# A change to a kernel

A Trainium2 kernel in raw Bass. Each change is traced through the code before it is run; then its result is given, and at the end why.

## The inputs

From the reference program:

~~~python
kernel_name = 'mk_seq_postln_d2_jaxref_r8_6058c7'
~~~

The reference program's inputs, by name, type and shape:

~~~text
L0_attn_resid: float32 [2, 2048, 128]
L0_attn_norm_w: float32 [128]
L0_attn_skip_w: float32 [256, 128]
L0_attn_in_w: float32 [256, 128]
L0_attn_conv_w: float32 [256, 1, 4]
L0_attn_conv_b: float32 [256]
L0_attn_Wd1: float32 [64, 256]
L0_attn_Wd2_w: float32 [256, 64]
L0_attn_Wd2_b: float32 [256]
L0_attn_WB: float32 [16, 256]
L0_attn_WC: float32 [16, 256]
L0_attn_A_log: float32 [256, 16]
L0_attn_W_D: float32 [256]
L0_attn_out_w: float32 [128, 256]
L0_ffn_weight: float32 [128, 128]
L0_ffn_bias: float32 [128]
L0_ffn_delta_w: float32 [128, 4]
L0_ffn_delta_act: float32 [1]
L1_attn_ln_gamma: float32 [128]
L1_attn_ln_beta: float32 [128]
L1_attn_Wq: float32 [128, 1024]
L1_attn_Wk: float32 [128, 1024]
L1_attn_Wv: float32 [128, 1024]
L1_attn_Wo: float32 [1024, 128]
L1_ffn_router_w: float32 [128, 8]
L1_ffn_router_b: float32 [8]
L1_ffn_sw1: float32 [128, 256]
L1_ffn_sb1: float32 [256]
L1_ffn_sw2: float32 [256, 128]
L1_ffn_sb2: float32 [128]
L1_ffn_rw1: float32 [8, 128, 256]
L1_ffn_rb1: float32 [8, 256]
L1_ffn_rw2: float32 [8, 256, 128]
L1_ffn_rb2: float32 [8, 128]
~~~

## The kernel

This version passes the check below. Parts that the changes do not touch are left out, as marked.

~~~python
from contextlib import ExitStack
import numpy as np
import concourse.bass as bass
from concourse import mybir
F32 = mybir.dt.float32
F32R = mybir.dt.float32r
BF16 = mybir.dt.bfloat16
U32 = mybir.dt.uint32
ALU = mybir.AluOpType
ACT = mybir.ActivationFunctionType
X_AXIS = mybir.AxisListType.X
P = 128
BANK = 512
BATCH, SEQ, D = 2, 2048, 128
TILES = SEQ // P
CHUNKS = SEQ // BANK
TPC = BANK // P
E, N, DDELTA, TAPS = 256, 16, 64, 4
EH = E // P
SCAN = 1024
SCANS = SEQ // SCAN
SLOTS = 2
# ... lines 23 to 27 left out
EXPERTS, HID = 8, 256
HH = HID // P
# ... lines 30 to 33 left out
def spread(ap, *dims):
    out = ap
    for _ in dims:
        out = out.unsqueeze(len(out.shape))
    return out.to_broadcast(list(ap.shape) + list(dims))
# ... lines 39 to 55 stand in the diff
    def __init__(self, engine, sem):
        self.engine, self.sem, self.n = engine, sem, 0
    def mark(self, ins):
        self.n += 1
        ins.then_inc(self.sem, 1)
    def wait(self):
        self.engine.wait_ge(self.sem, self.n)
# ... lines 63 to 94 left out
def square_act(nc, act, x, tmp, centred, squared, turn):
    act.wait_ge(centred, turn)
    nc.scalar.activation(tmp, x, ACT.Square).then_inc(squared, 1)
# ... lines 98 to 105 left out
def fp4_quantise(nc, st, x, blocks, amax, pow2, scale, gain, xs, pw, q, width=QBLOCK, scaled=None):
# ... lines 107 to 121 left out
def build(nc, ins, out):
    x_mid = [nc.dram_tensor(f"x_mid_{i}", (BATCH, SEQ, D), F32, kind="Internal").ap() for i in range(2)]
    with Phase(nc) as ph:
        ident = ph.sbuf("ident", [P, P])
        ident_bf = ph.sbuf("ident_bf", [P, P], BF16)
# ... lines 127 to 133 stand in the diff
                nc.gpsimd.memset(ones[:], 1.0).then_inc(made, 1)
                nc.gpsimd.memset(ident[:], 0.0).then_inc(made, 1)
                nc.gpsimd.memset(exponent[:], -0.5).then_inc(made, 1)
                pool.wait_ge(made, 3)
                nc.gpsimd.affine_select(out=ident[:], in_=ident[:], compare_op=ALU.not_equal, fill=1.0,
                                        base=0, pattern=[[-1, P]], channel_multiplier=1).then_inc(made, 1)
            @block.vector
            def _(dve):
                dve.wait_ge(made, 4)
                nc.vector.tensor_copy(ident_bf[:], ident[:]).then_inc(copied, 1)
# ... lines 144 to 151 stand in the diff
    return x[bass.ds(b, 1), c * BANK:(c + 1) * BANK, :].rearrange("a (t p) d -> p (a t) d", p=P)
def phase1(nc, ins, x_out, ident, ident_bf, ones, exponent, psum):
    with Phase(nc) as ph:
# ... lines 155 to 181 left out
        with Phase(nc) as su, nc.Block() as block:
# ... lines 183 to 185 left out
            step, w_quantised, w_turned = (su.sem(s) for s in ("step", "w_quantised", "w_turned"))
            loads = [
# ... lines 188 to 203 left out
            def _(sp):
                for dst, src in loads[0::2]:
                    sp.dma_start(dst, src).then_inc(weights, 16)
            @block.gpsimd
            def _(pool):
                nc.gpsimd.memset(pick_f[:], 0.0).then_inc(memset, 1)
                pool.wait_ge(memset, 1)
                for r in range(2):
                    nc.gpsimd.affine_select(out=pick_f[:], in_=pick_f[:], compare_op=ALU.not_equal, fill=1.0,
                                            base=-2 * N * r, pattern=[[-1, 2 * N], [0, P]],
                                            channel_multiplier=1).then_inc(picked, 1)
                    pool.wait_ge(picked, r + 1)
            @block.scalar
            def _(act):
                for dst, src in loads[1::2]:
                    act.dma_start(dst, src).then_inc(weights, 16)
                act.wait_ge(weights, 16 * len(loads))
                st = Steps(act, act_done)
                st.link(nc.scalar.activation(decay[:], decay[:], ACT.Exp))
                for d, g in ((delta_w, gain_w), (delta_act, gain_act)):
                    st.link(nc.scalar.activation(g[:], d[:], ACT.Tanh, scale=4.0))
                    st.link(nc.scalar.activation(g[:], g[:], ACT.Exp, scale=0.5 * LN2))
                act.wait_ge(picked, 2)
                st.link(nc.scalar.copy(pick[:], pick_f[:]))
# ... lines 228 to 249 left out
            def _(pe):
                pe.wait_ge(w_quantised, 1)
                nc.tensor.transpose(psum[:, 0:D], qw[:, 0, :], ident[:]).then_inc(w_turned, 1)
        nc.all_engine_barrier(sems_to_clear=sem_range(su.sems))
        resid = ph.sbuf("resid", [P, TILES, D])
        work = ph.sbuf("work", [P, TILES, D])
# ... lines 256 to 262 left out
        bc_rows = nc.dram_tensor("bc_rows", (2 * N, SEQ), F32, kind="Internal").ap()
# ... lines 264 to 267 left out
def mixer_inputs(nc, ph, ins, b, m):
    resid, work, xnT, xcT, gate, delta, dx, bc = (m[k] for k in "resid work xnT xcT gate delta dx bc".split())
    in_wT, taps, tap_wT, skip_wT, bcd_wT, d2_wT = (m[k] for k in "in_wT taps tap_wT skip_wT bcd_wT d2_wT".split())
    conv_b, d2_b, norm_w, stat, psum, ident, bc_rows = (m[k] for k in "conv_b d2_b norm_w stat psum ident bc_rows".split())
    PIECE = 2 * BANK
# ... lines 273 to 275 left out
    with Phase(nc) as su, nc.Block() as block:
# ... lines 277 to 279 left out
        loaded, step, var_ready, rstd_rough, normed, turned, xn_ready = (
# ... lines 281 to 289 left out
        def _(sp):
            for c in range(CHUNKS):
                sp.dma_start(resid[:, c * TPC:(c + 1) * TPC, :], tokens(ins["resid"], b, c)).then_inc(loaded, 16)
            sp.wait_ge(rows_done, CHUNKS)
            sp.dma_start(bc_rows, rows[:]).then_inc(rows_stored, 16)
            sp.wait_ge(rows_stored, 16)
        @block.gpsimd
        def _(pool):
            nc.gpsimd.memset(xnT[:, 0:TAPS - 1], 0.0).then_inc(xn_ready, 1)
# ... lines 299 to 427 left out
    nc.all_engine_barrier(sems_to_clear=sem_range(su.sems))
def by_pool(i, h):
    return h == 1 and i % 2 == 1
def mixer_scan(nc, m):
    xcT, gate, delta, dx, bc, carry, decay, w_d, pick, psum, ident, bc_rows, work, xnT = (
        m[k] for k in "xcT gate delta dx bc carry decay w_d pick psum ident bc_rows work xnT".split())
# ... lines 434 to 436 left out
    with Phase(nc) as su:
# ... lines 438 to 450 left out
        items = [(s, n) for s in range(SCANS) for n in range(N)]
# ... lines 452 to 454 left out
        with nc.Block() as block:
            @block.sync
            def _(sp):
                for i in range(len(items)):
                    if by_pool(i, 1):
                        k = pooled(i)
                        if k >= SLOTS:
                            sp.wait_ge(fed_by_pool, k - SLOTS + 1)
                        sp.dma_start(b_sb[:, k % SLOTS, :], row(i, 0)).then_inc(b_loaded[k % SLOTS], 16)
                    if i >= C_SLOTS:
                        sp.wait_ge(seen_ready, i - C_SLOTS + 1)
                    sp.dma_start(c_sb[:, i % C_SLOTS, :], row(i, 1)).then_inc(c_loaded[i % C_SLOTS], 16)
# ... lines 467 to 500 left out
            def _(act):
                for i, (s, n) in enumerate(items):
                    cols = slice(s * SCAN, (s + 1) * SCAN)
                    for h in range(EH):
# ... lines 505 to 507 left out
                        else:
                            if i >= SLOTS:
                                act.wait_ge(scanned[h], i - SLOTS + 1)
                            dst = a_bar[:, i % SLOTS, h, :]
                        nc.scalar.activation(dst, delta[:, h, cols], ACT.Exp,
                                             scale=decay[:, h, n:n + 1]).then_inc(a_ready[h], 1)
# ... lines 514 to 520 left out
            def _(dve):
# ... lines 522 to 546 left out
                def finish(s):
                    cols = slice(s * SCAN, (s + 1) * SCAN)
# ... lines 549 to 592 left out
        nc.all_engine_barrier(sems_to_clear=sem_range(su.sems))
def mixer_output(nc, x_out, b, m):
    resid, work, dx, out_wT, stat, gain_act, ffn_parts, ffn_bias, psum, ident_bf, six, two = (
        m[k] for k in "resid work dx out_wT stat gain_act ffn_parts ffn_bias psum ident_bf six two".split())
    with Phase(nc) as su:
# ... lines 598 to 602 left out
        projected, step, act_step, var_ready, rstd_rough, factors, normed, normed_act = (
            su.sem(s) for s in "projected step act_step var_ready rstd_rough factors normed normed_act".split())
        quantised, turned, turned_sb, multiplied, stored, scaled, biased = (
# ... lines 606 to 608 left out
        with nc.Block() as block:
# ... lines 610 to 629 left out
            def _(dve):
                st = Steps(dve, step)
                flat = lambda ap: ap.rearrange("p t d -> p (t d)")
                for c in range(CHUNKS):
                    dve.wait_ge(projected, TPC * (c + 1))
                    cols = slice(c * BANK, (c + 1) * BANK)
# ... lines 636 to 651 left out
                for c in range(CHUNKS):
                    dve.wait_ge(multiplied, TPC * (c + 1))
                    cols = slice(c * BANK, (c + 1) * BANK)
# ... lines 655 to 658 left out
            def _(pool):
                pool.wait_ge(scaled, 1)
                nc.gpsimd.tensor_tensor(resid[:], resid[:], ffn_bias[:].unsqueeze(1).to_broadcast([P, TILES, D]),
                                        ALU.add).then_inc(biased, 1)
            @block.sync
            def _(sp):
                for c in range(CHUNKS):
                    sp.wait_ge(normed, HALF + (c + 1) * TPC // 2)
                    sp.wait_ge(normed_act, HALF + (c + 1) * TPC // 2)
                    sp.dma_start(tokens(x_out, b, c), resid[:, c * TPC:(c + 1) * TPC, :]).then_inc(stored, 16)
                sp.wait_ge(stored, 16 * CHUNKS)
            @block.scalar
            def _(act):
                nc.scalar.preload_act_table_set(EXP_LN)
                st = Steps(act, act_step)
# ... lines 674 to 680 stand in the diff
        stat = ph.sbuf("stat2", [P, 4, TILES])
        six = ph.sbuf("six2", [P, TILES, 6])
        two = ph.sbuf("two2", [P, TILES, 2])
# ... lines 684 to 686 left out
        w_o = ph.sbuf("w_o", [P, 2, D])
# ... lines 688 to 693 left out
        row_ones = ph.sbuf("row_ones", [P, P], F32R)
        quarters = ph.sbuf("quarters", [P, 2, 2, PAIR_MAXES])
        o_raw = ph.sbuf("o_raw", [P, BANK])
# ... lines 697 to 712 stand in the diff
                    st.link(nc.vector.memset(zero_one[:, 0:1], 0.0))
                    st.link(nc.vector.memset(zero_one[:, 1:2], 1.0))
                    for i in range(2):
                        nc.vector.tensor_copy(row_shift[:, i, :], zero_one[:, 0:1].to_broadcast([P, BANK])).then_inc(filled, 1)
                    nc.vector.tensor_copy(row_ones[:], zero_one[:, 0:1].to_broadcast([P, P])).then_inc(filled, 1)
                    dve.wait_ge(filled, 3)
                    for h in range(2):
                        nc.vector.tensor_copy(row_ones[64 * h:64 * h + 2, :],
# ... lines 721 to 735 stand in the diff
        with nc.Block() as block:
            @block.sync
            def _(sp):
                for c in range(CHUNKS):
                    sp.dma_start(xa[:, c * TPC:(c + 1) * TPC, :], tokens(x_in, b, c)).then_inc(loaded, 16)
                for pair in range(2):
                    for i, w in enumerate(("Wq", "Wk", "Wv")):
                        sp.dma_start(w_qkv[:, pair, i, :], ins[w][:, pair * P:(pair + 1) * P]).then_inc(weights, 16)
                    sp.dma_start(w_o[:, pair, :], ins["Wo"][pair * P:(pair + 1) * P, :]).then_inc(weights, 16)
                sp.wait_ge(weights, 128)
            @block.vector
            def _(dve):
                st = Steps(dve, step)
                dve.wait_ge(loaded, 16 * CHUNKS)
                gather_dve(nc, st, xa, six, 0, TILES)
                layer_norm_dve(nc, dve, st, xa, TILES, six, two, stat, var_ready, rstd_rough, factors, 1, normed)
                for c in range(CHUNKS):
                    dve.wait_ge(turned, c + 1)
                    nc.vector.tensor_scalar(xaT[:, c * BANK:(c + 1) * BANK], banks(psum, c), gamma[:, 0:1], beta[:, 0:1],
                                            ALU.mult, ALU.add).then_inc(turned_sb, 1)
                dve.wait_ge(turned_sb, CHUNKS)
            @block.scalar
            def _(act):
                nc.scalar.preload_act_table_set(EXP_LN)
                layer_norm_act(nc, act, Steps(act, act_step), xa, TILES, stat, var_ready, rstd_rough, factors, 1, normed_act)
            @block.tensor
            def _(pe):
                for c in range(CHUNKS):
                    pe.wait_ge(normed, (c + 1) * TPC // 2)
                    pe.wait_ge(normed_act, (c + 1) * TPC // 2)
                    for j in range(TPC):
                        last = nc.tensor.transpose(psum[:, c * BANK + j * P:c * BANK + (j + 1) * P], xa[:, c * TPC + j, :], ident[:])
                    last.then_inc(turned, 1)
        nc.all_engine_barrier(sems_to_clear=sem_range(su.sems))
KT = TILES
LIVE = 8
PAIR_MAXES = TPC * CHUNKS
AHEAD = 6
# ... lines 774 to 785 left out
        last = nc.tensor.matmul(max_banks[:, piece(h)], q[hi(h), c * BANK + j * P:c * BANK + (j + 1) * P],
                                k[hi(h), piece(quarter)], start=True, stop=True)
# ... lines 788 to 802 left out
def project(nc, dst, w, xaT, i):
    c = i % CHUNKS
    if i < 2 * CHUNKS:
        return nc.tensor.matmul(dst, w[:, 1 - i // CHUNKS, :], xaT[:, piece(c)], start=True, stop=True)
    for j in range(TPC):
        last = nc.tensor.matmul(dst[:, j * P:(j + 1) * P], xaT[:, (c * TPC + j) * P:(c * TPC + j + 1) * P], w[:, 2, :],
                                start=True, stop=True)
    return last
# ... lines 811 to 820 stand in the diff
         shift_psum, shift_read) = (su.sem(s) for s in (
            "step proj_psum rounded raw_ready rest_done_v rest_done_g v_read max_psum max_read shift_ready "
            "shift_psum shift_read").split())
        BY_V = CHUNKS
        steps = [(0, n) for n in range(PAIR_MAXES)] + [(1, n) for n in range(AHEAD)]
        AFTER = {2 * j + 1: j + CHUNKS + 1 for j in range(2 * CHUNKS - 1)}
        max_banks = lambda s: banks(psum, 4 + 2 * (s % 2), 2)
# ... lines 828 to 833 stand in the diff
                    old = i - 4
                    if 0 <= old < BY_V:
# ... lines 836 to 841 left out
                for s, (c, n) in enumerate(steps):
# ... lines 843 to 852 left out
            def _(pool):
                for i in range(BY_V, 2 * CHUNKS):
                    pool.wait_ge(rounded, i + 1)
                    pool.wait_ge(raw_ready, i - BY_V + 1)
                    rest_part(nc.gpsimd, raw[:, i - BY_V, :], qm, qr, i).then_inc(rest_done_g, 1)
                pool.wait_ge(rest_done_g, 2 * CHUNKS - BY_V)
            @block.scalar
            def _(act):
# ... lines 861 to 871 left out
                for h in range(2):
                    at = 64 * h
                    nc.scalar.copy(row_shift[at:at + 2, 0, :], psum[at:at + 2, 0:BANK]).then_inc(shift_read, 1)
# ... lines 875 to 878 left out
            def _(dve):
# ... lines 880 to 884 left out
                for s, (c, n) in enumerate(steps):
                    dve.wait_ge(max_psum, s + 1)
                    read_max(nc, quarters[:, c % 2], max_banks(s), n).then_inc(max_read, 1)
                    if s == PAIR_MAXES - 1:
                        dve.wait_ge(max_read, PAIR_MAXES)
# ... lines 890 to 896 stand in the diff
    o_raw, den_g, rec = (m[k] for k in "o_raw den_g rec".split())
    GC = PAIRS * CHUNKS
    units = [(g, kt) for g in range(GC) for kt in range(KT)]
    uses = []
    for u, (g, kt) in enumerate(units):
# ... lines 902 to 908 left out
        elif what is not None and g + CHUNKS < GC:
            uses.append((what, g, u))
    at_unit = {u: k for k, (what, g, u) in enumerate(uses)}
# ... lines 912 to 918 stand in the diff
        (weights, out_weight, step, max_psum, max_read, shift_ready, shift_read, s_psum, p_ready, pv_done, added_g,
         o_copied, rec_rough, rec_step, rec_ready, o_ready, rounded, bank7_full, bank7_free) = (
            su.sem(s) for s in (
                "weights out_weight step max_psum max_read shift_ready shift_read s_psum p_ready pv_done added_g "
                "o_copied rec_rough rec_step rec_ready o_ready rounded bank7_full bank7_free").split())
# ... lines 924 to 930 left out
        with nc.Block() as block:
            @block.sync
            def _(sp):
                for pair in range(PAIRS - 2):
                    to, cols = pair % 2, slice((pair + 2) * P, (pair + 3) * P)
                    if pair:
                        sp.wait_ge(bank7_full, use_of[2, CHUNKS * pair - 1] + 1)
                    for i, w in enumerate(("Wq", "Wk", "Wv")):
                        sp.dma_start(w_qkv[:, to, i, :], ins[w][:, cols]).then_inc(weights, 16)
                    sp.wait_ge(weights, 48 * (pair + 1))
                    sp.wait_ge(bank7_full, use_of["out", CHUNKS * pair + CHUNKS - 1] + 1)
                    sp.dma_start(w_o[:, to, :], ins["Wo"][cols, :]).then_inc(out_weight, 16)
                    sp.wait_ge(out_weight, 16 * (pair + 1))
            @block.tensor
            def _(pe):
# ... lines 946 to 954 left out
                def scores(u):
# ... lines 956 to 961 left out
                    keys, cols = slice(kt * P, (kt + 1) * P), piece(g % CHUNKS)
                    terms = [(km[:, keys], qm[:, cols]), (km[:, keys], qr[:, cols]), (kr[:, keys], qm[:, cols]),
# ... lines 964 to 1062 left out
            def _(pool):
                n = 0
                for u, (g, kt) in enumerate(units):
# ... lines 1066 to 1068 left out
                    src = flat(p[:, u % LIVE])
                    pool.wait_ge(p_ready, u + 1)
                    if kt == 1:
                        if g >= 2:
                            pool.wait_ge(bank7_full, use_of["den", g - 2] + 1)
                        first = flat(p[:, (u - 1) % LIVE])
                    else:
                        pool.wait_ge(added_g, n)
                        first = sums
# ... lines 1078 to 1081 left out
            def _(dve):
# ... lines 1083 to 1100 left out
                def add_outputs(k):
                    what, g, _ = uses[k]
                    cols = piece(g % CHUNKS)
# ... lines 1104 to 1128 left out
                        normalise(uses[at_unit[u - 4]][1])
                dve.wait_ge(bank7_free, len(uses))
        nc.all_engine_barrier(sems_to_clear=sem_range(su.sems))
# ... lines 1132 to 1138 stand in the diff
        den_psum, rec_rough, o_ready, out_psum, added = (
            su.sem(s) for s in "den_psum rec_rough o_ready out_psum added".split())
        den_bank, out_bank = banks(psum, 6), banks(psum, 7)
        with nc.Block() as block:
            @block.sync
            def _(sp):
                for c in range(CHUNKS):
                    sp.dma_start(x_tok[:, c * TPC:(c + 1) * TPC, :], tokens(x_in, b, c)).then_inc(loaded, 16)
                for c in range(CHUNKS):
                    sp.wait_ge(normed, (c + 1) * TPC // 2)
                    sp.wait_ge(normed_act, (c + 1) * TPC // 2)
                    sp.dma_start(tokens(x_out, b, c), x_tok[:, c * TPC:(c + 1) * TPC, :]).then_inc(stored, 16)
                sp.wait_ge(stored, 16 * CHUNKS)
# ... lines 1152 to 1166 left out
            def _(dve):
# ... lines 1168 to 1176 left out
                dve.wait_ge(loaded, 16 * CHUNKS)
                for c in range(CHUNKS):
                    dve.wait_ge(turned, c + 1)
                    cols = slice(c * BANK, (c + 1) * BANK)
# ... lines 1181 to 1184 left out
            def _(act):
                nc.scalar.preload_act_table_set(EXP_LN)
                st = Steps(act, act_step)
                act.wait_ge(den_psum, 1)
                st.link(nc.scalar.activation(rec[:], den_bank, ACT.Ln))
# ... lines 1190 to 1240 stand in the diff
        probs = ph.sbuf("probs", [P, TPC, EXPERTS])
# ... lines 1242 to 1257 stand in the diff
            turn_bank, small_bank = banks(psum, 6), banks(psum, 7)
            with nc.Block() as block:
# ... lines 1260 to 1278 stand in the diff
                    def turn_x(u):
                        pe.wait_ge(loaded, 16 * (u + 1))
                        if u:
                            pe.wait_ge(w_turned_sb, u)
                        for j in range(TPC):
                            last = nc.tensor.transpose(turn_bank[:, j * P:(j + 1) * P], x[:, u % 2, j, :], ident[:])
                        last.then_inc(turned, 1)
                    def route(u):
                        pe.wait_ge(turned_sb, u + 1)
                        if u:
                            pe.wait_ge(biased, u)
                        for j in range(TPC):
                            last = nc.tensor.matmul(small_bank[:, j * EXPERTS:(j + 1) * EXPERTS], xT[:, u % 2, j * P:(j + 1) * P],
                                                    router_w[:], start=True, stop=True)
                        last.then_inc(logits, 1)
                    def up(k):
# ... lines 1295 to 1303 stand in the diff
                        pe.wait_ge(hid_ready, HH * (k + 1))
                        if k >= 2:
# ... lines 1306 to 1311 stand in the diff
                                nc.tensor.matmul(dst, weightT[:, u % 2, j * P:(j + 1) * P], down_b[:], start=True, stop=False)
                            for h in range(HH):
                                last = nc.tensor.matmul(dst, hid[:, k % 2, h, j * P:(j + 1) * P], down_w[:, e, h, :],
# ... lines 1315 to 1320 stand in the diff
                        if k + 1 < len(steps):
                            up(k + 1)
                        if e == W_TURN_AT:
                            pe.wait_ge(weighted, u + 1)
# ... lines 1325 to 1333 stand in the diff
                def _(act):
                    def copy_x(u):
# ... lines 1336 to 1347 stand in the diff
                            act.wait_ge(down_psum, k - 1)
                        for h in range(HH):
                            nc.scalar.activation(hid[:, k % 2, h, :], up_bank(k)[:, h * BANK:(h + 1) * BANK], ACT.Gelu,
                                                 bias=up_b[:, e, h:h + 1]).then_inc(hid_ready, 1)
                        if e == 1 and u:
                            square_act(nc, act, mixed[:, (u - 1) % 2], work[:], centred, squared, u)
                        if e == W_TURN_AT + 1:
# ... lines 1355 to 1366 stand in the diff
                    wide = lambda ap: ap.unsqueeze(2).to_broadcast([P, TPC, EXPERTS])
                    mean, ss, y, t = (stat[:, i, 0:TPC] for i in range(4))
                    def bias(u):
                        dve.wait_ge(logits, u + 1)
                        st.link(nc.vector.tensor_tensor(probs[:], small_bank[:, 0:TPC * EXPERTS].rearrange("p (t e) -> p t e", e=EXPERTS),
                                                        router_b[:].unsqueeze(1).to_broadcast([P, TPC, EXPERTS]), ALU.add))
                        st.link(nc.vector.reduce_max(col[:, 0, :], probs[:], X_AXIS))
                        nc.vector.tensor_tensor(probs[:], probs[:], wide(col[:, 0, :]), ALU.subtract).then_inc(biased, 1)
                    def choose(u):
                        dve.wait_ge(exped, u + 1)
# ... lines 1377 to 1389 left out
                        if u >= 2:
                            dve.wait_ge(w_turned, u - 1)
                        nc.vector.tensor_tensor(weight[:, u % 2, :, 0:EXPERTS], mask[:], probs[:], ALU.mult).then_inc(weighted, 1)
                        dve.wait_ge(weighted, u + 1)
                    def centre(u):
                        m = mixed[:, u % 2]
                        st.link(nc.vector.reduce_sum(mean, m, X_AXIS))
                        st.link(nc.vector.tensor_scalar(mean, mean, 1.0 / D, None, ALU.mult))
                        nc.vector.tensor_tensor(m, m, spread(mean, D), ALU.subtract).then_inc(centred, 1)
                    def variance(u):
                        dve.wait_ge(squared, u + 1)
                        st.link(nc.vector.reduce_sum(ss, work[:], X_AXIS))
                        nc.vector.tensor_scalar(ss, ss, 1.0 / D, EPS, ALU.mult, ALU.add).then_inc(var_ready, 1)
                    def scale(u):
# ... lines 1404 to 1413 stand in the diff
                        if e < ALL - 1:
                            share = EXPERTS * u + e
                            if share >= 2:
                                dve.wait_ge(summed, share - 1)
                            nc.vector.tensor_tensor(part[:, e % 2], src, spread(weight[:, u % 2, :, e], D), ALU.mult).then_inc(down_read, 1)
                        else:
                            dve.wait_ge(summed, EXPERTS * (u + 1))
                            nc.vector.tensor_tensor(mixed[:, u % 2], mixed[:, u % 2], src, ALU.add).then_inc(down_read, 1)
                            dve.wait_ge(down_read, k + 1)
                            centre(u)
                        if u and e == 0:
# ... lines 1425 to 1441 stand in the diff
                        for e in range(EXPERTS):
                            pool.wait_ge(down_read, ALL * u + e + 1)
                            if e:
                                pool.wait_ge(summed, EXPERTS * u + e)
                            nc.gpsimd.tensor_tensor(mixed[:, u % 2], x[:, u % 2] if e == 0 else mixed[:, u % 2],
# ... lines 1447 to 1453 stand in the diff
        return np.ascontiguousarray(a)
    i = {k: np.asarray(v) for k, v in inputs.items()}
    return {
# ... lines 1457 to 1477 left out
    ins = {name[3:]: nc.dram_tensor(name, a.shape, mybir.dt.from_np(a.dtype), kind="ExternalInput").ap()
           for name, a in arrays.items()}
# ... lines 1480 to 1482 left out
~~~

## The check

Each version is built for the chip and then run in the instruction-level simulator with its race detector on. The run must end, and the outputs must be finite and agree with the reference within bounds. A version can fail by a data race, a semaphore race, a deadlock, NaN or inf, wrong values, a read of memory that it has not written, or a refusal by the build. The simulator fills memory that was never written with NaN and refuses most reads of bytes that still belong to an earlier tile.

## Change 1, to the kernel above

~~~diff
--- before.py
+++ after.py
@@ -39,17 +39,17 @@
 def sem_range(sems):
     return range(min(s.num for s in sems), max(s.num for s in sems) + 1)
 class Phase:
-    def __init__(self, nc):
-        self.nc, self.ctx, self.sems = nc, ExitStack(), []
+    def __init__(self, nc, tag=""):
+        self.nc, self.tag, self.ctx, self.sems = nc, tag, ExitStack(), []
     def __enter__(self):
         self.ctx.__enter__()
         return self
     def __exit__(self, *a):
         return self.ctx.__exit__(*a)
     def sbuf(self, name, shape, dt=F32):
-        return self.ctx.enter_context(self.nc.sbuf_tensor(name, shape, dt))
+        return self.ctx.enter_context(self.nc.sbuf_tensor(name + self.tag, shape, dt))
     def sem(self, name):
-        s = self.ctx.enter_context(self.nc.semaphore(name))
+        s = self.ctx.enter_context(self.nc.semaphore(name + self.tag))
         self.sems.append(s)
         return s
 class Steps:
@@ -127,7 +127,7 @@
         ones = ph.sbuf("ones", [P, P])
         exponent = ph.sbuf("exponent", [P, TPC])
         psum = ph.ctx.enter_context(nc.psum_tensor("psum", [P, 8 * BANK], F32))
-        made, copied = ph.sem("made"), ph.sem("copied")
+        made, copied, experts_loaded = ph.sem("made"), ph.sem("copied"), ph.sem("experts_loaded")
         with nc.Block() as block:
             @block.gpsimd
             def _(pool):
@@ -144,8 +144,10 @@
                 dve.wait_ge(copied, 1)
         shared = dict(ident=ident, ident_bf=ident_bf, ones=ones, exponent=exponent, psum=psum)
         phase1(nc, ins, x_mid[0], **shared)
-        phase2(nc, ins, x_mid[0], x_mid[1], **shared)
-        phase3(nc, ins, x_mid[1], out, **shared)
+        with Phase(nc) as late:
+            experts = expert_weights(late, ins, experts_loaded)
+            phase2(nc, ins, x_mid[0], x_mid[1], experts, **shared)
+            phase3(nc, ins, x_mid[1], out, experts, **shared)
 def banks(psum, first, count=1, parts=P):
     return psum[0:parts, first * BANK:(first + count) * BANK]
 def tokens(x, b, c):
@@ -674,7 +676,7 @@
                 for turn in (1, 2):
                     layer_norm_act(nc, act, st, resid, TILES, stat, *norm, turn, normed_act)
         nc.all_engine_barrier(sems_to_clear=sem_range(su.sems))
-def phase2(nc, ins, x_in, x_out, ident, ident_bf, ones, exponent, psum):
+def phase2(nc, ins, x_in, x_out, experts, ident, ident_bf, ones, exponent, psum):
     with Phase(nc) as ph:
         xaT = ph.sbuf("xaT", [P, SEQ])
         attnT = ph.sbuf("attnT", [P, SEQ])
@@ -697,16 +699,20 @@
         den_g = ph.sbuf("den_g", [P, 2, 2, BANK])
         rec = ph.sbuf("rec", [P, BANK])
         newt = ph.sbuf("newt", [P, BANK])
-        common = {k: x for k, x in locals().items() if k not in ("nc", "x_in", "x_out", "ins", "ph")}
+        common = {k: x for k, x in locals().items() if k not in ("nc", "x_in", "x_out", "ins", "ph", "experts")}
         with Phase(nc) as su:
             zero_one = su.sbuf("zero_one", [P, 2])
-            loaded, filled, constants, step = (su.sem(s) for s in ("loaded", "filled", "constants", "step"))
+            loaded, filled, cleared, step = (su.sem(s) for s in ("loaded", "filled", "cleared", "step"))
             with nc.Block() as block:
                 @block.sync
                 def _(sp):
                     sp.dma_start(gamma[:], ins["ln_gamma"]).then_inc(loaded, 16)
                     sp.dma_start(beta[:], ins["ln_beta"]).then_inc(loaded, 16)
                     sp.wait_ge(loaded, 32)
+                @block.gpsimd
+                def _(pool):
+                    nc.gpsimd.memset(experts["down_b"][:], 0.0).then_inc(cleared, 1)
+                    pool.wait_ge(cleared, 1)
                 @block.vector
                 def _(dve):
                     st = Steps(dve, step)
@@ -721,15 +727,15 @@
                                               zero_one[64 * h:64 * h + 2, 1:2].to_broadcast([2, P])).then_inc(filled, 1)
                     dve.wait_ge(filled, 5)
             nc.all_engine_barrier(sems_to_clear=sem_range(su.sems))
-        with nc.Fori(0, BATCH) as b:
+        for b in range(BATCH):
             attention_input(nc, ins, x_in, b, common)
-            attention_first(nc, common)
-            attention_pairs(nc, ins, common)
+            attention_first(nc, b, common, experts if b == 0 else None)
+            attention_pairs(nc, ins, b, common)
             attention_output(nc, x_in, x_out, b, common)
 def attention_input(nc, ins, x_in, b, m):
     xaT, attnT, stat, six, two, gamma, beta, psum, ident, w_qkv, w_o = (
         m[k] for k in "xaT attnT stat six two gamma beta psum ident w_qkv w_o".split())
-    with Phase(nc) as su:
+    with Phase(nc, f"_{b}") as su:
         xa = su.sbuf("xa", [P, TILES, D])
         loaded, step, act_step, var_ready, rstd_rough, factors, normed, normed_act, turned, turned_sb, weights = (
             su.sem(s) for s in "loaded step act_step var_ready rstd_rough factors normed normed_act turned turned_sb weights".split())
@@ -811,10 +817,10 @@
 def rest_part(engine, src, main, rest, i):
     c = piece(i % CHUNKS)
     return engine.tensor_tensor(rest[:, c], src, main[:, c].bitcast(F32), ALU.subtract)
-def attention_first(nc, m):
+def attention_first(nc, b, m, experts):
     xaT, w_qkv, w_o, v, k_main, k_rest, q_main, q_rest, row_shift, quarters, ident_bf, psum = (
         m[k] for k in "xaT w_qkv w_o v k_main k_rest q_main q_rest row_shift quarters ident_bf psum".split())
-    with Phase(nc) as su:
+    with Phase(nc, f"_{b}") as su:
         maxima = su.sbuf("maxima0", [P, 2 * TPC])
         shift = su.sbuf("shift0", [P, 2 * TPC, 2], BF16)
         (step, proj_psum, rounded, raw_ready, rest_done_v, rest_done_g, v_read, max_psum, max_read, shift_ready,
@@ -828,6 +834,11 @@
         raw = su.sbuf("raw", [P, 2 * CHUNKS - BY_V, BANK])
         km, kr, qm, qr = (t[:, 0] for t in (k_main, k_rest, q_main, q_rest))
         with nc.Block() as block:
+            if experts is not None:
+                @block.sync
+                def _(sp):
+                    for dst, src in experts["loads"]:
+                        sp.dma_start(dst, src).then_inc(experts["loaded"], 16)
             @block.tensor
             def _(pe):
                 def projection(i):
@@ -890,7 +901,7 @@
                         make_shift(nc, st, quarters[:, 0], maxima[:], shift).then_inc(shift_ready, 1)
                 dve.wait_ge(max_read, len(steps))
         nc.all_engine_barrier(sems_to_clear=sem_range(su.sems))
-def attention_pairs(nc, ins, m):
+def attention_pairs(nc, ins, b, m):
     xaT, attnT, w_qkv, w_o, v, k_main, k_rest, q_main, q_rest, ones, ident_bf, psum = (
         m[k] for k in "xaT attnT w_qkv w_o v k_main k_rest q_main q_rest ones ident_bf psum".split())
     row_shift, row_ones, quarters = (m[k] for k in "row_shift row_ones quarters".split())
@@ -912,7 +923,7 @@
     use_of = {(what, g): k for k, (what, g, u) in enumerate(uses)}
     max_units = [u for u, (g, kt) in enumerate(units) if max_step(g, kt)[0] < GC]
     adds = KT - 1
-    with Phase(nc) as su:
+    with Phase(nc, f"_{b}") as su:
         p = su.sbuf("p", [P, LIVE, 2, BANK])
         maxima = su.sbuf("maxima", [P, 2 * TPC])
         shift = su.sbuf("shift", [P, 2 * TPC, 2], BF16)
@@ -1132,7 +1143,7 @@
 def attention_output(nc, x_in, x_out, b, m):
     attnT, stat, six, two, psum, ident = (m[k] for k in "attnT stat six two psum ident".split())
     o_raw, den_g, rec, newt, w_o, ones = (m[k] for k in "o_raw den_g rec newt w_o ones".split())
-    with Phase(nc) as su:
+    with Phase(nc, f"_{b}") as su:
         x_tok = su.sbuf("x_tok", [P, TILES, D])
         loaded, step, act_step, var_ready, rstd_rough, factors, normed, normed_act, turned, stored = (
             su.sem(s) for s in "loaded step act_step var_ready rstd_rough factors normed normed_act turned stored".split())
@@ -1190,51 +1201,39 @@
                 nc.scalar.activation(rec[:], rec[:], ACT.Exp, scale=-1.0).then_inc(rec_rough, 1)
                 layer_norm_act(nc, act, st, x_tok, TILES, stat, var_ready, rstd_rough, factors, 1, normed_act)
         nc.all_engine_barrier(sems_to_clear=sem_range(su.sems))
-def phase3(nc, ins, x_in, out, ident, ident_bf, ones, exponent, psum):
-    ALL = EXPERTS + 1
+ALL = EXPERTS + 1
+GROUPS = BATCH * CHUNKS
+def expert_weights(ph, ins, loaded):
+    up_w = ph.sbuf("up_w", [P, ALL, HID])
+    down_w = ph.sbuf("down_w", [P, ALL, HH, D])
+    up_b = ph.sbuf("up_b", [P, ALL, HH])
+    down_b = ph.sbuf("down_b", [P, D])
+    router_w = ph.sbuf("router_w", [P, EXPERTS])
+    router_b = ph.sbuf("router_b", [P, EXPERTS])
+    loads = [
+        (up_w[:, 0:EXPERTS, :], ins["rw1"].rearrange("e d h -> d e h")),
+        (up_w[:, EXPERTS, :], ins["sw1"]),
+        (down_w[:, EXPERTS], ins["sw2"].rearrange("(k p) d -> p k d", p=P)),
+        (up_b[:, 0:EXPERTS, :], ins["rb1"].rearrange("p (e k) -> p e k", e=EXPERTS)),
+        (up_b[:, EXPERTS, :], ins["sb1"]),
+        (down_b[0:EXPERTS, :], ins["rb2"]), (down_b[EXPERTS:ALL, :], ins["sb2"]),
+        (router_w[:], ins["router_w"]),
+        (router_b[:], ins["router_b"].unsqueeze(0).to_broadcast([P, EXPERTS])),
+    ] + [(down_w[:, e], ins["rw2"][e, :, :].rearrange("(k p) d -> p k d", p=P)) for e in range(EXPERTS)]
+    return locals()
+def phase3(nc, ins, x_in, out, experts, ident, ident_bf, ones, exponent, psum):
+    up_w, down_w, up_b, down_b, router_w, router_b, loads, weights_loaded = (
+        experts[k] for k in "up_w down_w up_b down_b router_w router_b loads loaded".split())
     with Phase(nc) as ph:
-        up_w = ph.sbuf("up_w", [P, ALL, HID])
-        down_w = ph.sbuf("down_w", [P, ALL, HH, D])
-        up_b = ph.sbuf("up_b", [P, ALL, HH])
-        down_b = ph.sbuf("down_b", [ALL, D])
-        router_w = ph.sbuf("router_w", [P, EXPERTS])
-        router_b = ph.sbuf("router_b", [P, EXPERTS])
         order = ph.sbuf("order", [P, EXPERTS])
+        order_i = ph.sbuf("order_i", [P, EXPERTS], mybir.dt.int32)
+        up_main = ph.sbuf("up_main", [P, ALL, HID], F32R)
+        up_rest = ph.sbuf("up_rest", [P, ALL, HID], F32R)
         stat = ph.sbuf("stat3", [P, 4, TILES])
-        with Phase(nc) as su:
-            loaded, made = su.sem("loaded"), su.sem("order_made")
-            order_i = su.sbuf("order_i", [P, EXPERTS], mybir.dt.int32)
-            loads = [
-                (up_w[:, 0:EXPERTS, :], ins["rw1"].rearrange("e d h -> d e h")),
-                (up_w[:, EXPERTS, :], ins["sw1"]),
-                (down_w[:, EXPERTS], ins["sw2"].rearrange("(k p) d -> p k d", p=P)),
-                (up_b[:, 0:EXPERTS, :], ins["rb1"].rearrange("p (e k) -> p e k", e=EXPERTS)),
-                (up_b[:, EXPERTS, :], ins["sb1"]),
-                (down_b[0:EXPERTS, :], ins["rb2"]), (down_b[EXPERTS:ALL, :], ins["sb2"]),
-                (router_w[:], ins["router_w"]),
-                (router_b[:], ins["router_b"].unsqueeze(0).to_broadcast([P, EXPERTS])),
-            ] + [(down_w[:, e], ins["rw2"][e, :, :].rearrange("(k p) d -> p k d", p=P)) for e in range(EXPERTS)]
-            with nc.Block() as block:
-                @block.sync
-                def _(sp):
-                    for dst, src in loads[0::2]:
-                        sp.dma_start(dst, src).then_inc(loaded, 16)
-                    sp.wait_ge(loaded, 16 * len(loads))
-                @block.scalar
-                def _(act):
-                    for dst, src in loads[1::2]:
-                        act.dma_start(dst, src).then_inc(loaded, 16)
-                @block.gpsimd
-                def _(pool):
-                    nc.gpsimd.iota(order_i[:], [[1, EXPERTS]], base=-EXPERTS, channel_multiplier=0).then_inc(made, 1)
-                @block.vector
-                def _(dve):
-                    dve.wait_ge(made, 1)
-                    nc.vector.tensor_copy(order[:], order_i[:]).then_inc(made, 1)
-                    dve.wait_ge(made, 2)
-            nc.all_engine_barrier(sems_to_clear=sem_range(su.sems))
         x = ph.sbuf("x3", [P, 2, TPC, D])
         xT = ph.sbuf("x3T", [P, 2, BANK])
+        x_main = ph.sbuf("x3_main", [P, 2, BANK], F32R)
+        x_rest = ph.sbuf("x3_rest", [P, 2, BANK], F32R)
         mixed = ph.sbuf("mixed", [P, 2, TPC, D])
         part = ph.sbuf("part", [P, 2, TPC, D])
         work = ph.sbuf("work3", [P, TPC, D])
@@ -1242,16 +1241,16 @@
         left = ph.sbuf("left", [P, TPC, EXPERTS])
         mask = ph.sbuf("mask", [P, TPC, EXPERTS])
         weight = ph.sbuf("weight", [P, 2, TPC, ALL])
-        weightT = ph.sbuf("weightT", [ALL, 2, BANK])
+        weightT = ph.sbuf("weightT", [P, 2, BANK])
         col = ph.sbuf("col", [P, 2, TPC])
         hid = ph.sbuf("hid", [P, 2, HH, BANK])
         W_TURN_AT, X_TURN_AT, ROUTE_AT, SHARE_AT = 2, 3, 5, 7
-        steps = [(u, e) for u in range(CHUNKS) for e in range(ALL)]
-        with nc.Fori(0, BATCH) as b, Phase(nc) as su:
-            (loaded, step, turned, turned_sb, logits, biased, exped, weighted, w_turned, w_turned_sb,
+        steps = [(u, e) for u in range(GROUPS) for e in range(ALL)]
+        with Phase(nc) as su:
+            (loaded, order_made, cleared, step, turned, turned_sb, split, x_split, main_ready, rest_ready, logits, biased, exped, weighted, w_turned, w_turned_sb,
              up_psum, hid_ready, down_psum, down_read, summed, centred, squared, var_ready, rstd_rough, normed, stored) = (
                 su.sem(s) for s in (
-                    "loaded step turned turned_sb logits biased exped weighted w_turned w_turned_sb up_psum "
+                    "loaded order_made cleared step turned turned_sb split x_split main_ready rest_ready logits biased exped weighted w_turned w_turned_sb up_psum "
                     "hid_ready down_psum down_read summed centred squared var_ready rstd_rough normed stored").split())
             up_bank = lambda k: banks(psum, 2 * (k % 2), 2)
             down_bank = lambda k: banks(psum, 4 + k % 2)
@@ -1260,19 +1259,19 @@
                 @block.sync
                 def _(sp):
                     def load(u):
-                        sp.dma_start(x[:, u % 2], tokens(x_in, b, u)).then_inc(loaded, 16)
+                        sp.dma_start(x[:, u % 2], tokens(x_in, u // CHUNKS, u % CHUNKS)).then_inc(loaded, 16)
                     load(0)
                     sp.wait_ge(loaded, 16)
                     load(1)
-                    for u in range(CHUNKS):
-                        if u + 2 < CHUNKS:
+                    for u in range(GROUPS):
+                        if u + 2 < GROUPS:
                             sp.wait_ge(summed, EXPERTS * u + 1)
                             sp.wait_ge(turned, u + 1)
                             sp.wait_ge(loaded, 16 * (u + 2))
                             load(u + 2)
                         sp.wait_ge(normed, u + 1)
-                        sp.dma_start(tokens(out, b, u), mixed[:, u % 2]).then_inc(stored, 16)
-                        if u + 2 < CHUNKS or u == CHUNKS - 1:
+                        sp.dma_start(tokens(out, u // CHUNKS, u % CHUNKS), mixed[:, u % 2]).then_inc(stored, 16)
+                        if u + 2 < GROUPS or u == GROUPS - 1:
                             sp.wait_ge(stored, 16 * (u + 1))
                 @block.tensor
                 def _(pe):
@@ -1295,9 +1294,18 @@
                         u, e = steps[k]
                         if k >= 2:
                             pe.wait_ge(hid_ready, HH * (k - 1))
+                        if u == 0:
+                            pe.wait_ge(main_ready, e + 1)
+                            pe.wait_ge(rest_ready, e + 1)
+                        if e == 0:
+                            pe.wait_ge(split, u + 1)
+                            pe.wait_ge(x_split, u + 1)
                         for h in range(HH):
-                            last = nc.tensor.matmul(up_bank(k)[:, h * BANK:(h + 1) * BANK], up_w[:, e, h * P:(h + 1) * P],
-                                                    xT[:, u % 2], start=True, stop=True)
+                            cols = slice(h * P, (h + 1) * P)
+                            terms = ((up_main, x_main), (up_main, x_rest), (up_rest, x_main))
+                            for i, (left, right) in enumerate(terms):
+                                last = nc.tensor.matmul(up_bank(k)[:, h * BANK:(h + 1) * BANK], left[:, e, cols], right[:, u % 2],
+                                                        start=(i == 0), stop=(i == len(terms) - 1))
                         last.then_inc(up_psum, 1)
                     def down(k):
                         u, e = steps[k]
@@ -1306,6 +1314,7 @@
                             pe.wait_ge(down_read, k - 1)
                         if e == ALL - 1:
                             pe.wait_ge(w_turned_sb, u + 1)
+                            pe.wait_ge(cleared, 1)
                         for j in range(TPC):
                             dst = down_bank(k)[:, j * P:(j + 1) * P]
                             if e == ALL - 1:
@@ -1315,6 +1324,7 @@
                                                         start=(h == 0 and e < ALL - 1), stop=(h == HH - 1))
                         last.then_inc(down_psum, 1)
                     turn_x(0)
+                    pe.wait_ge(weights_loaded, 16 * len(loads))
                     route(0)
                     up(0)
                     for k, (u, e) in enumerate(steps):
@@ -1325,9 +1335,9 @@
                             for j in range(TPC):
                                 last = nc.tensor.transpose(turn_bank[0:ALL, j * P:(j + 1) * P], weight[:, u % 2, j, :], ident[:])
                             last.then_inc(w_turned, 1)
-                        if e == X_TURN_AT and u + 1 < CHUNKS:
+                        if e == X_TURN_AT and u + 1 < GROUPS:
                             turn_x(u + 1)
-                        if e == ROUTE_AT and u + 1 < CHUNKS:
+                        if e == ROUTE_AT and u + 1 < GROUPS:
                             route(u + 1)
                         down(k)
                 @block.scalar
@@ -1336,12 +1346,18 @@
                         act.wait_ge(turned, u + 1)
                         if u >= 2:
                             act.wait_ge(up_psum, ALL * (u - 1))
+                        nc.scalar.copy(x_main[:, u % 2], turn_bank).then_inc(split, 1)
                         nc.scalar.copy(xT[:, u % 2], turn_bank).then_inc(turned_sb, 1)
                     def share(u):
                         act.wait_ge(biased, u + 1)
                         nc.scalar.activation(probs[:], probs[:], ACT.Exp).then_inc(exped, 1)
+                    act.wait_ge(weights_loaded, 16 * len(loads))
+                    for e in range(3):
+                        nc.scalar.copy(up_main[:, e, :], up_w[:, e, :]).then_inc(main_ready, 1)
                     copy_x(0)
                     share(0)
+                    for e in range(3, ALL):
+                        nc.scalar.copy(up_main[:, e, :], up_w[:, e, :]).then_inc(main_ready, 1)
                     for k, (u, e) in enumerate(steps):
                         act.wait_ge(up_psum, k + 1)
                         if k >= 2:
@@ -1355,12 +1371,13 @@
                             act.wait_ge(w_turned, u + 1)
                             if u >= 2:
                                 act.wait_ge(down_psum, ALL * (u - 1))
-                            nc.scalar.copy(weightT[:, u % 2], turn_bank[0:ALL, :]).then_inc(w_turned_sb, 1)
-                        if e == X_TURN_AT + 1 and u + 1 < CHUNKS:
+                            act.wait_ge(cleared, 1)
+                            nc.scalar.copy(weightT[0:ALL, u % 2], turn_bank[0:ALL, :]).then_inc(w_turned_sb, 1)
+                        if e == X_TURN_AT + 1 and u + 1 < GROUPS:
                             copy_x(u + 1)
-                        if e == SHARE_AT and u + 1 < CHUNKS:
+                        if e == SHARE_AT and u + 1 < GROUPS:
                             share(u + 1)
-                    square_act(nc, act, mixed[:, (CHUNKS - 1) % 2], work[:], centred, squared, CHUNKS)
+                    square_act(nc, act, mixed[:, (GROUPS - 1) % 2], work[:], centred, squared, GROUPS)
                 @block.vector
                 def _(dve):
                     st = Steps(dve, step)
@@ -1404,10 +1421,28 @@
                         dve.wait_ge(rstd_rough, u + 1)
                         newton(nc, st, y, ss, t)
                         nc.vector.tensor_tensor(mixed[:, u % 2], mixed[:, u % 2], spread(y, D), ALU.mult).then_inc(normed, 1)
+                    def rest_of_x(u):
+                        dve.wait_ge(split, u + 1)
+                        dve.wait_ge(turned_sb, u + 1)
+                        if u >= 2:
+                            dve.wait_ge(up_psum, ALL * (u - 1))
+                        nc.vector.tensor_tensor(x_rest[:, u % 2], xT[:, u % 2], x_main[:, u % 2].bitcast(F32),
+                                                ALU.subtract).then_inc(x_split, 1)
+                    def rest_of_weights(first, last):
+                        for e in range(first, last):
+                            dve.wait_ge(main_ready, e + 1)
+                            nc.vector.tensor_tensor(up_rest[:, e, :], up_w[:, e, :], up_main[:, e, :].bitcast(F32),
+                                                    ALU.subtract).then_inc(rest_ready, 1)
+                    dve.wait_ge(order_made, 2)
+                    nc.vector.tensor_copy(order[:], order_i[:]).then_inc(order_made, 1)
                     for u in range(2):
                         st.link(nc.vector.memset(weight[:, u, :, EXPERTS:ALL], 1.0))
+                    dve.wait_ge(order_made, 3)
+                    rest_of_weights(0, 3)
+                    rest_of_x(0)
                     bias(0)
                     choose(0)
+                    rest_of_weights(3, ALL)
                     for k, (u, e) in enumerate(steps):
                         dve.wait_ge(down_psum, k + 1)
                         src = down_bank(k).rearrange("p (t d) -> p t d", d=D)
@@ -1425,17 +1460,21 @@
                             variance(u - 1)
                         if u and e == 1:
                             scale(u - 1)
-                        if e == ROUTE_AT and u + 1 < CHUNKS:
+                        if e == X_TURN_AT + 1 and u + 1 < GROUPS:
+                            rest_of_x(u + 1)
+                        if e == ROUTE_AT and u + 1 < GROUPS:
                             bias(u + 1)
-                        if e == SHARE_AT and u + 1 < CHUNKS:
+                        if e == SHARE_AT and u + 1 < GROUPS:
                             choose(u + 1)
-                    variance(CHUNKS - 1)
-                    scale(CHUNKS - 1)
+                    variance(GROUPS - 1)
+                    scale(GROUPS - 1)
                 @block.gpsimd
                 def _(pool):
                     def power(u):
                         inverse_root_pool(nc, pool, stat, TPC, exponent, var_ready, rstd_rough, u + 1)
-                    for u in range(CHUNKS):
+                    nc.gpsimd.iota(order_i[:], [[1, EXPERTS]], base=-EXPERTS, channel_multiplier=0).then_inc(order_made, 2)
+                    nc.gpsimd.memset(weightT[:], 0.0).then_inc(cleared, 1)
+                    for u in range(GROUPS):
                         pool.wait_ge(loaded, 16 * (u + 1))
                         if u >= 2:
                             pool.wait_ge(stored, 16 * (u - 1))
@@ -1447,7 +1486,7 @@
                                                     part[:, e % 2], ALU.add).then_inc(summed, 1)
                             if e == 0 and u:
                                 power(u - 1)
-                    power(CHUNKS - 1)
+                    power(GROUPS - 1)
             nc.all_engine_barrier(sems_to_clear=sem_range(su.sems))
 def lay_out(**inputs):
     def c(a):
~~~

### Trace

1. Hunks in order.
- `Phase` gains `tag`, appended to tensor and semaphore names.
- `build`: new semaphore `experts_loaded`; phase `late` holds the expert weights over `phase2` and `phase3`.
- `phase2`: takes `experts`; `constants` becomes `cleared`; Pool memsets `down_b`; `Fori` becomes a python loop; tags `_{b}`.
- `attention_first`: for b = 0, SP issues 17 expert loads on `experts_loaded`.
- `expert_weights`: `down_b` grows to [P, D].
- `phase3`: set-up block and barrier removed; new `up_main`, `up_rest`, `x_main`, `x_rest` (F32R); `weightT` grows to [P, 2, BANK]; `steps` covers GROUPS = 8, 72 steps.
- SP: indices `u // CHUNKS`, `u % CHUNKS`.
- PE: three-term `up`; waits on `main_ready`, `rest_ready`, `split`, `x_split`, `cleared`, `weights_loaded`.
- ACT: copies into `x_main`, `up_main`, `weightT[0:ALL]`.
- DVE: `rest_of_x`, `rest_of_weights`, `order` copy.
- Pool: iota with `order_made` +2, memset of `weightT`.

2. Names. `return locals()` holds `loaded`, `loads` and the six tensors, so every key asked for exists. In `up`, `left` is rebound as a loop variable, local to `up`; the SBUF `left` stays intact. `ALL` at module level is resolved at call time.

3. Expert loads. Is the memset of `down_b` ordered before the DMAs into rows 0:9? `pool.wait_ge(cleared, 1)` and the barrier end that block, and the loads come two blocks later. `loads` has 9 + 8 = 17 entries, so the count is 272. `experts_loaded` belongs to the outer phase and is made before every `su` semaphore, so it lies outside each `sem_range(su.sems)` as long as numbers follow allocation. It is incremented once (b = 0) and waited only at the full 272. No wait in `attention_first` follows these DMAs; they write only `late` tensors, which phase 2 never touches.

4. Who waits on 272? The removed block carried `loaded` = 272, `made` 1 and 2, and a barrier. PE waits before `route(0)` (`router_w`, later `down_w`, `down_b`). ACT waits before copying `up_w` and before the Gelu with `up_b`. DVE has no direct wait: `up_w` is read after `main_ready` ≥ e + 1, raised by ACT after its wait; `router_b` is read after `logits` ≥ 1, raised by PE after its wait. Both chains reach 272.

5. `order`. Iota gives `order_made` = 2; DVE waits 2, copies, gives 3, waits 3 before `choose(0)`. One incrementer at each value.

6. Start-up for deadlock. ACT: `main_ready` 1..3, `copy_x(0)` needs `turned` 1 (PE `turn_x(0)`, needs only `loaded` 16), `share(0)` needs `biased` 1. DVE: `rest_of_weights(0, 3)`, `rest_of_x(0)` (`split`, `turned_sb` 1), `bias(0)` needs `logits` 1, from `route(0)` after `turned_sb` 1. ACT then gives `exped` 1 and `main_ready` 4..9; DVE runs `choose(0)` and `rest_ready` 4..9, none of which needs PE. `up(0)` needs `main_ready` 1, `rest_ready` 1, `split` 1, `x_split` 1, all available. `up(8)` needs 9 and 9, produced before either engine's loop.

7. Steady state. `up(9)` (u = 1, e = 0) is issued at k = 8 and needs `x_split` 2. DVE gives it at k = 4, after `down_psum` 5 and `split` 2. ACT gives `split` 2 at k = 4, after `turned` 2 from PE at k = 3. PE issues `down(4)` without DVE's step 4. Last trip: `rest_of_x(7)` at k = 58 waits `up_psum` ≥ 54, `up(63)` waits `x_split` 8. No cycle forms.

8. Slot reuse. `x_main[:, u % 2]` and `x_rest[:, u % 2]` for u = 2 overwrite slot 0, read by `up(0..8)`; both writers wait `up_psum` ≥ 9. Does ACT's overwrite of `xT` and `x_main` slot 0 race DVE's `rest_of_x(0)` reads? `up(0)` waited `x_split` 1, and `up_psum` ≥ 9 follows it. `route(0)`'s read of `xT` precedes `up(0)` on PE, and the Trainium skill, "PSUM — Partial Sum Buffer", states that matmuls start and complete in program order.

9. `turn_bank` (bank 6). The new copy into `x_main` reads it and signals `split`. Does the next PE write wait for that read? The weight transpose at (u, 2) has printed `pe.wait_ge(weighted, u + 1)`; moreover `up` for (u, 0), issued earlier on PE, waited `split` ≥ u + 1 and `x_split` ≥ u + 1, the latter behind `turned_sb`. Both ACT reads are complete by then. `turn_x(u + 1)` waits `w_turned_sb` ≥ u + 1, unchanged. Both readers are ACT, so no second engine reads the bank.

10. `weightT`. Pool clears all 128 partitions; ACT waits `cleared` 1 before writing rows 0:9; PE waits `cleared` 1 and `w_turned_sb` before reading. The contraction over 128 rows is nine real rows plus 0 × 0, with `down_b` rows 9:128 zero from step 3. Slot reuse waits `down_psum` ≥ 9 for u = 2.

11. Groups beyond 4. The waits for u ≥ 2 already ran for u = 2, 3. SP: at u = 5, waits `summed` 41, `turned` 6, `loaded` 112, loads group 7. Are two stores in flight at a threshold? u = 0..5 wait `stored` = 16(u + 1) at once; u = 6 does not, u = 7 waits 128. Pool's last wait is u = 7: 96, with store 6 needing `normed` 7, which DVE gives at (7, 1) after `power(6)`, issued by Pool after that wait. So 112 cannot arrive first. Pool waits `loaded` 16(u + 1) while SP issues load u + 1 only after waiting that same value, as for u = 0.

12. Operands and values. F32R outputs from ACT copy and DVE subtract feed F32R matmuls with N = 512, one bank each, `start` on the first term per bank. `main·main + main·rest + rest·main` drops only `rest·rest`, second order in the rounding. The Trainium skill does not say whether ScalarE may write float32r; the attention split that would show the engine lies in omitted lines.

13. Space. `late` adds 9216 + 9216 + 72 + 512 + 32 + 32 = 19080 bytes per partition on top of phase 2. Printed phase 2 sizes in `attention_pairs`: `xaT`, `attnT` 16384, `p` 32768, `den_g` 8192, `o_raw`, `rec`, `newt` 6144, small items about 3 KiB, near 65 KiB. Shapes of `v`, `k_main`, `k_rest`, `q_main`, `q_rest`, `w_qkv`, `row_shift` are left out, so the total cannot be formed. Phase 3 stays near 80 KiB, far under 208.

14. Weighing. No printed line leaves a read, a reuse or a threshold open. The open points are phase 2's SBUF total and the ScalarE float32r write, both build matters undecided by the printed code. The riskiest new access is ACT's read of `turn_bank` into `x_main` against the next transpose, closed by `pe.wait_ge(split, u + 1)`. The version should pass.

Verdict before the run: it passes the check (chance of passing: 70 in 100).

### Result

The version passed the check. It also gave the right result on a Trainium2 chip.

## Why change 1 passed

A near version failed with a semaphore race:

~~~text
SemaphoreRace: Pool (I-31701) clears semaphore 167:experts_loaded from 272 to 0 but is not ordered after these increments of it, which may then land after it:
  SP (I-2408) (incremented it to 96)
  SP (I-2409) (incremented it to 112)
  SP (I-2410) (incremented it to 128)
  SP (I-2411) (incremented it to 144)
  SP (I-2412) (incremented it to 160)
  SP (I-2413) (incremented it to 176)
  SP (I-2414) (incremented it to 192)
  SP (I-2415) (incremented it to 208)
~~~

From that version to this one (the hunks that bear on the fault; 3 others are left out):

~~~diff
--- before.py
+++ after.py
@@ -128,5 +128,5 @@
         exponent = ph.sbuf("exponent", [P, TPC])
         psum = ph.ctx.enter_context(nc.psum_tensor("psum", [P, 8 * BANK], F32))
-        made, copied = ph.sem("made"), ph.sem("copied")
+        made, copied, experts_loaded = ph.sem("made"), ph.sem("copied"), ph.sem("experts_loaded")
         with nc.Block() as block:
             @block.gpsimd
@@ -146,5 +146,5 @@
         phase1(nc, ins, x_mid[0], **shared)
         with Phase(nc) as late:
-            experts = expert_weights(late, ins)
+            experts = expert_weights(late, ins, experts_loaded)
             phase2(nc, ins, x_mid[0], x_mid[1], experts, **shared)
             phase3(nc, ins, x_mid[1], out, experts, **shared)
@@ -1204,5 +1204,5 @@
 ALL = EXPERTS + 1
 GROUPS = BATCH * CHUNKS
-def expert_weights(ph, ins):
+def expert_weights(ph, ins, loaded):
     up_w = ph.sbuf("up_w", [P, ALL, HID])
     down_w = ph.sbuf("down_w", [P, ALL, HH, D])
@@ -1211,5 +1211,4 @@
     router_w = ph.sbuf("router_w", [P, EXPERTS])
     router_b = ph.sbuf("router_b", [P, EXPERTS])
-    loaded = ph.sem("experts_loaded")
     loads = [
         (up_w[:, 0:EXPERTS, :], ins["rw1"].rearrange("e d h -> d e h")),
~~~

The weak point is `experts_loaded`. SP issues 17 DMAs on it in `attention_first` for b = 0, and nothing waits for 17 × 16 = 272 until `pe.wait_ge(weights_loaded, 16 * len(loads))` and the ACT twin in `phase3`. In between, every phase 2 block ends with `sems_to_clear=sem_range(su.sems)`. By the code, `sem_range` covers every number from the smallest to the largest of the block's semaphores, not only its own. The rule comes from the message: a clear must be ordered after every earlier increment of that semaphore.

The near version made the semaphore with `loaded = ph.sem("experts_loaded")` inside `expert_weights`, after `phase1` had released its semaphores. It got number 167, and Pool (I-31701) cleared it from 272 with no order after SP's increments, I-2408 (96) to I-2415 (208). The message does not name the barrier. It is likely a phase 2 barrier whose range spanned 167, since the barrier closing `phase3` follows the waits at 272. A hang of those waits after such a clear is not run.

The line that holds is `made, copied, experts_loaded = ph.sem("made"), ph.sem("copied"), ph.sem("experts_loaded")`, which takes the number before `phase1` allocates or frees anything. The same barriers stand in the passing kernel before the change, where the printed semaphores that keep a count across them, `made` and `copied`, are also made before `phase1` and have all their increments waited for before it. The numbering itself is not printed; the check and the chip run both passed.

The trace in hindsight. Step 3 decided it: `experts_loaded` is made before every `su` semaphore and waited only at 272. Step 3's clause "which phase 2 never touches" holds only once the loads are issued: phase 2's set-up block clears `down_b`, as step 3 itself says. Step 3 rested on a guess, "as long as numbers follow allocation"; the near version shows that creation before phase 2's blocks alone was not enough, and the pass supports creation before `phase1`. Step 14 ranked the `turn_bank` read as riskiest, while the recorded fault lay in this semaphore. Steps 12 and 13 rested on left-out lines. The result settles both doubts: the ScalarE float32r write builds and ran right on the chip, and phase 2 fits SBUF with the extra 19080 bytes.

To carry over. When DMAs are issued early and waited for only several barriers later, check that their semaphore's number cannot fall inside any min-to-max range those barriers clear, and look at where the semaphore is created relative to phases that have already released theirs.
